# Normalised recurrent layer, then a scaled gated MLP, with residuals

A Trainium2 kernel in raw Bass, and a series of changes to it. Each change is traced through the code, then its result is given.

The sequence is cut into `NB` blocks of `T` steps for two batch rows; each block is normalised, transposed, projected to `u`, run through a recurrence, projected to `y`, normalised, and sent through `KI` gate/up/down chunks into `z`. TensorE works in the PSUM banks `wide` and `gate_up`; VectorE and ScalarE read those banks, GpSimd takes roots, residual sums and the low parts, and SP loads and stores. In each chunk `fuse` writes `fused`, `high_parts` copies it to `fused_hi`, `low_parts` forms `fused_lo`, and `down_products` consumes both, with `NF = 3` slots. Counting semaphores order the engines, while a `Timetable` built beforehand gives every job a place and `weave` merges each engine's strands by place. TensorE jobs added through `t.tensor` form one chain, so their program order is the order in which they are laid.

## The inputs

The reference program's inputs, by name, type and shape:

~~~text
L0_attn_x: float32 [2, 1024, 512]
L0_attn_W_in: float32 [1024, 512]
L0_attn_b_in: float32 [1024]
L0_attn_W_out: float32 [512, 1024]
L0_attn_b_out: float32 [512]
L0_attn_gamma: float32 [1024]
L0_attn_beta: float32 [1024]
L0_ffn_gate_w: float32 [512, 1536]
L0_ffn_up_w: float32 [512, 1536]
L0_ffn_down_w: float32 [1536, 512]
L0_ffn_gate_scale: float32 [1536]
L0_ffn_up_scale: float32 [1536]
L0_ffn_down_scale: float32 [512]
~~~

## The kernel

This version passes the check below. Parts that the changes do not touch are left out, as marked.

~~~python
from contextlib import ExitStack
from dataclasses import dataclass, field
import concourse.bass as bass
from concourse import mybir
P = 128
F32 = mybir.dt.float32
F32R = mybir.dt.float32r
I32 = mybir.dt.int32
ALU = mybir.AluOpType
ACT = mybir.ActivationFunctionType
AX_X = mybir.AxisListType.X
LN_EPS = 1e-5
EXPONENT_BITS = 0x7F800000
LEAST_NORMAL = 2.0 ** -6
ROUNDING_CONSTANT = 1.5 * 2.0 ** 20
E4M3FN_MAX = 448.0
HUGE = 1e38
def weave(*strands):
    waiting = []
    for strand in strands:
        place = next(strand, None)
        if place is not None:
            waiting.append([place, strand])
    while waiting:
        i = min(range(len(waiting)), key=lambda k: waiting[k][0])
        place = next(waiting[i][1], None)
        if place is None:
            waiting.pop(i)
# ... lines 29 to 41 left out
class Timetable:
    def __init__(self, last_step, two_chains_from):
        self.jobs = {}
        self.last_step = last_step
        self.two_chains_from = two_chains_from
        self.tensor_before = None
    def add(self, engine, name, steps, after, rank, two_ports=False, no_ports=False):
        self.jobs[name] = Job(engine, steps, list(after), rank, two_ports, no_ports)
    def tensor(self, name, steps, after, rank=0.0):
        after = list(after)
        if self.tensor_before is not None:
            after.append((self.tensor_before, 0.0))
        self.tensor_before = name
        self.add("tensor", name, steps, after, rank)
    def lay(self):
# ... lines 57 to 70 left out
        while len(begin) < len(self.jobs) or running:
# ... lines 72 to 80 left out
            for engine, names in open_jobs.items():
# ... lines 82 to 108 left out
                if engine == "gpsimd" and not job.no_ports:
                    pool_until = free[engine]
                if engine == "vector" and job.two_ports:
                    shared_until = now + 1.1
            tick += 1
            assert tick < 20000, [name for name in self.jobs if name not in begin][:8]
        return begin
U_STEPS, Y_STEPS, TRANSPOSE_STEPS, GATE_UP_STEPS, DOWN_STEPS, FIRST_U_STEPS, ROUND_STEPS = 7.0, 14.0, 1.0, 3.9, 1.9, 7.4, 2.8
ROOT_STEPS, NORM_STEPS, RESIDUAL_STEPS, LOW_STEPS = 1.7, 2.8, 2.8, 1.6
SIDE_STEPS = 0.95
BEHIND_TENSOR, BEHIND_SIDE, BEHIND_POOL = 1.0, 0.3, 0.5
ISSUE_STEPS, LOAD_STEPS, LOAD_LANDS = 1.0, 1.5, 7.0
ADD_ISSUE_STEPS, SETTLE_ISSUE_STEPS, SUM_STEPS, SUM_LANDS = 2.2, 1.9, 3.0, 6.0
ENGINE_FREE = {"tensor": -4.0, "vector": -18.0, "scalar": -1.5, "gpsimd": -20.0, "sync": -24.0, "dma": -9.5}
LAG = 3
DOWN_RANK, NEGATE_RANK, ISSUE_RANK, PEAK_RANK, FIRST_X1_RANK = 20.0, 0.0, -2.0, 150.0, -4.0
FIRST_Y_AT_CHUNK = 4
BETWEEN = {
    1: {2: "y023", 9: "y1", 11: "x0 x1", 13: "u0", 14: "u1", 15: "u2 t0 u3 t1 Y001"},
    2: {1: "y023", 7: "y1", 9: "x0 x1", 10: "u0", 12: "u1", 14: "u2", 15: "u3 t0 t1 Y0"},
    3: {5: "y1", 7: "x0 x1", 8: "u0", 9: "u1", 11: "u2", 14: "u3", 15: "Y001 t0 t1 Y023"},
    4: {3: "y101", 4: "y123", 6: "x0 x1", 7: "u0", 8: "u1", 9: "u2", 10: "u3", 14: "Y001", 15: "Y023 t0 t1 Y1"},
    5: {12: "t0", 13: "t1", 14: "Y001", 15: "Y023"},
    6: {4: "y1", 12: "t0 t1"},
}
GATE_UP_PIECES = 24
TENSOR_FIRST = 16
X2 = -1.2
X_BEHIND = 8.0
PEAKS_FROM = 60.0
WARM_PRODUCTS = 4
W_OUT_FROM, W_OUT_EVERY = 8.0, 6.0
TWO_CHAINS_FROM = 2
NG, NF = 2, 3
PACE = 1.05
def row_parts(kind, n, b, last):
    if kind == "x":
        return 4 if n >= TWO_CHAINS_FROM + 2 else 2
    if kind in ("z", "low"):
        return 2
    return 2 if n < 2 or (n, b) == (last, 1) else 4
def chunk_parts(p, last):
    return 2 if 1 <= p < last else 1
def by_transfer(i):
    return i >= 28 or i in (9, 13, 17, 21)
def transfer_pieces(i):
    return sum(by_transfer(k) for k in range(i))
def tensor_pieces(i):
    return i - transfer_pieces(i)
def timetable(NB, T, batch, KH, KI, NP, raw_before, bank_before, rounder_before, peaks_from):
    t = Timetable(NB * T, TWO_CHAINS_FROM * T)
    LAST = NB - 1
    TH = T // batch
    def side(engine, name, after, rank, steps=SIDE_STEPS, two_ports=False):
        t.add(engine, name, steps, after, rank, two_ports)
    def rank(n, k):
        return 100.0 * n + k
    def pair(*name):
        return [(*name, h) for h in range(2)]
    def rows(kind, name, n, b):
        return [(name, n, b, h) for h in range(row_parts(kind, n, b, LAST))]
    def tokens(name, p, i):
        return [(name, p, i, h) for h in range(chunk_parts(p, LAST))]
    def norm_x(n, after, k):
        for b in range(batch):
            for name in rows("x", "x_half", n, b):
                side("vector", name, after, k)
            side("vector", ("x_whole", n, b), [(v, 0.0) for v in rows("x", "x_half", n, b)], k)
            side("gpsimd", ("x_root", n, b), [(("x_whole", n, b), 0.2)], k, ROOT_STEPS)
            side("gpsimd", ("x_norm", n, b), [(("x_root", n, b), 0.0)], k, NORM_STEPS)
    def transpose_x(n, b, k):
        after = [(v, 0.2) for v in rows("y", "y_copy", n - 2, b)] if n >= 4 else []
        if n == 3:
            after = [(v, 0.2) for v in tokens("fuse", 0, KI - NG + b)]
        t.tensor(("t1", n, b), TRANSPOSE_STEPS, [(("x_norm", n, b), 0.2)] + after, k)
        for h in range(2):
            side("scalar", ("t1_copy", n, b, h), [(("t1", n, b), 0.5)], k)
    def project_u(n, m, k):
            after = [((*("t1_copy", n, b), h), 0.2) for b in range(batch) for h in range(2)]
            if m >= 2:
                after += [(("u_copy", n, m - 2, q), 0.2) for q in range(4)]
            t.tensor(("u", n, m), U_STEPS, after, k)
            for q in range(4):
                side("scalar", ("u_copy", n, m, q), [(("u", n, m), BEHIND_TENSOR)], k)
    def project_y(n, b, k, parts=range(4)):
        for part in parts:
            t.tensor(("y", n, b, part), Y_STEPS / 4,
# ... lines 196 to 209 left out
        else:
            for h in range(2):
                side("vector", ("residual", n, b, h), [(("y_norm", n, b, h), 0.2)], k, two_ports=True)
            summed = pair("residual", n, b)
        for h in range(row_parts("r", n, b, LAST)):
            side("vector", ("r_half", n, b, h), [(summed[h], BEHIND_POOL)], k)
        side("vector", ("r_whole", n, b), [(v, 0.0) for v in rows("r", "r_half", n, b)], k)
        side("gpsimd", ("r_root", n, b), [(("r_whole", n, b), 0.2)], k, ROOT_STEPS)
        for name in rows("r", "r_norm", n, b):
            side("vector", name, [(("r_root", n, b), BEHIND_POOL)], k, two_ports=True)
    def transpose_x1(n, b, after, k):
        t.tensor(("t2", n, b), TRANSPOSE_STEPS, [(v, 0.2) for v in rows("r", "r_norm", n, b)] + after, k)
        for h in range(2):
            side("scalar", ("x1_high", n, b, h), [(("t2", n, b), 0.5)], k)
        for name in rows("low", "x1_low", n, b):
            side("vector", name, [(("t2", n, b), 0.5)] + [(v, 0.4) for v in pair("x1_high", n, b)], k)
    def gate_up(p, i, after, k):
        if KI * p + i >= NG:
            after = after + [(v, 0.1) for v in tokens("fuse", *divmod(KI * p + i - NG, KI))]
        t.tensor(("gate_up", p, i), GATE_UP_STEPS, after, k)
        read = [(("down", *divmod(KI * p + i - NF, KI)), 0.1)] if KI * p + i >= NF else []
        side("scalar", ("gate", p, i), [(("gate_up", p, i), BEHIND_TENSOR)], k)
        for h in range(chunk_parts(p, LAST)):
            side("vector", ("fuse", p, i, h), [(("gate", p, i), BEHIND_SIDE)], k)
        side("scalar", ("high", p, i), [(v, BEHIND_SIDE) for v in tokens("fuse", p, i)] + read, k)
        side("gpsimd", ("low", p, i), [(("high", p, i), 0.1)], k, LOW_STEPS)
    def down(p, i, k, after=()):
        t.tensor(("down", p, i), DOWN_STEPS, [(("low", p, i), 0.1), *after], k)
    def norm_z(n, b, after, k, k_copy=None):
        for h in range(row_parts("z", n, b, LAST)):
            side("vector", ("z_copy", n, b, h), [(after, BEHIND_TENSOR)], k if k_copy is None else k_copy)
            side("vector", ("z_half", n, b, h), [(("z_copy", n, b, h), 0.0)], k)
        side("vector", ("z_whole", n, b), [(v, 0.0) for v in rows("z", "z_half", n, b)], k)
        side("gpsimd", ("z_root", n, b), [(("z_whole", n, b), 0.2)], k, ROOT_STEPS)
        if n < LAST:
            side("gpsimd", ("z_norm", n, b), [(("z_root", n, b), 0.0)], k, NORM_STEPS)
            done = [("z_norm", n, b)]
        else:
            for h in range(2):
                side("vector", ("z_norm", n, b, h), [(("z_root", n, b), BEHIND_POOL)], k, two_ports=True)
            done = pair("z_norm", n, b)
        if n < LAST or b < batch - 1:
            side("gpsimd", ("z_add", n, b), [(v, 0.2) for v in done], k, RESIDUAL_STEPS)
        else:
            for h in range(2):
                side("vector", ("z_add", n, b, h), [(v, 0.2) for v in done], k)
    def load(name, after, parts=1):
        t.add("sync", name, ISSUE_STEPS * parts, after, 0.0)
        t.add("dma", ("landed", *name), LOAD_STEPS * parts, [(name, 0.0)], 0.0)
        return [(("landed", *name), LOAD_LANDS)]
    def done(i):
        return [(("settled", i), SUM_LANDS)] if by_transfer(i) else [(v, 0.2) for v in pair("take", i)]
    def read(i):
        return [(("settled", i), SUM_LANDS)] if by_transfer(i) else [(("round", i), 0.3)]
    def unrounded(i):
        if by_transfer(i):
            return [(("summed", i), SUM_LANDS)] + [(v, 0.2) for v in pair("negate", i)]
        return [(("round", i), 0.3)]
    def converted(pieces):
        return [v for i in pieces for v in done(i)]
    def weights():
        before = {}
        def behind(strand, name):
            after = [(before[strand], 0.0)] if strand in before else []
            before[strand] = name
            return after
# ... lines 276 to 330 left out
    def next_x(n):
        x_landed[n] = load(("x_load", n), [(("t1", n - 1, b), X_BEHIND if n < 4 else 0.3) for b in range(batch)], parts=batch)
        norm_x(n, x_landed[n], rank(n - 1, 10) if n > 2 else X2)
    next_x(2)
# ... lines 335 to 338 left out
    project_u(2, 1, rank(1, 4))
    def split_next(p, tiles):
        for b in tiles:
            if p == 0:
                scaled = [(("take", i, h), 0.1) for i in range(NP) if not by_transfer(i) for h in range(2)]
            elif p < LAST - 1:
                scaled = [(v, 0.1) for v in rows("z", "z_copy", p - 1, b)]
            else:
                scaled = [(v, 0.1) for v in rows("y", "y_copy", p, b)]
            transpose_x1(p, b, scaled, rank(p, 6) if p > 1 else rank(p + 1, 5) if p > 0 else FIRST_X1_RANK)
    def lay_first(p, n):
        for m in range(2, KH // 2):
            split_next(0, [m - 2])
            project_u(n, m, rank(n - 1, 4))
        next_x(n + 1)
        low = [(v, 0.2) for b in range(batch) for v in rows("low", "x1_low", p, b)]
        for i in range(KI):
            after = list(low) if i == 0 else []
            if i % 4 == 0:
                after += converted(range(2 * i, 2 * i + 8))
            if i == 2:
                after += converted(i for i in range(NP) if not by_transfer(i))
            if i == FIRST_Y_AT_CHUNK:
                project_y(p + 1, 0, rank(n - 1, 6))
            gate_up(p, i, after, rank(n - 1, 7) + 0.1 * i)
            if i >= LAG:
                down(p, i - LAG, rank(n - 1, 7) + 0.1 * i, after=converted([GATE_UP_PIECES + i - LAG]))
        project_y(p + 1, 1, rank(n - 1, 6))
        for i in range(KI - LAG, KI):
            if i == KI - LAG:
                for b in range(batch):
                    transpose_x(3, b, rank(n, 0))
            if i == KI - 1:
                project_u(3, 0, rank(n, 4))
            down(p, i, rank(n - 1, 9), after=converted([GATE_UP_PIECES + i]))
        for m in range(1, KH // 2):
            if m == 2:
                split_next(1, [0])
            project_u(3, m, rank(n, 4))
        split_next(1, [1])
        project_y(2, 0, rank(n, 6), [0, 1])
    def lay_between(p, item):
        kind, number = item[0], int(item[1])
        parts = [int(c) for c in item[2:]] or range(4)
        if kind == "y":
            project_y(p + 1, number, rank(p + 1, 8), parts)
        elif kind == "Y":
            project_y(p + 2, number, rank(p + 2, 6), parts)
        elif kind == "x":
            transpose_x(p + 3, number, rank(p + 1, 0))
        elif kind == "u":
            project_u(p + 3, number, rank(p + 1, 4))
        elif kind == "t":
            split_next(p + 1, [number])
    lay_first(0, 2)
    for p in range(LAST):
        n = p + 2
        if p > 0:
            if n + 1 <= LAST:
                next_x(n + 1)
            for i in range(KI + LAG + 1):
                for item in BETWEEN[p].get(i, "").split():
                    lay_between(p, item)
                if i < KI:
                    low = [(v, 0.2) for b in range(batch) for v in rows("low", "x1_low", p, b)] if i == 0 else []
                    gate_up(p, i, low, rank(n - 1, 4.5) + 0.01 * i)
                if LAG <= i < KI + LAG:
                    down(p, i - LAG, rank(n - 1, 7 if i < KI else 9) + 0.1 * i)
        for b in range(batch):
            norm_z(p, b, ("down", p, KI - 1), rank(n - 1, 20) if p > 0 else rank(n, 30),
                   rank(n - 1, 5) if p > 0 else None)
        if n <= LAST:
            load(("x_res", n), [(("z_add", p, b), 0.2) for b in range(batch)], parts=batch)
    for i in range(KI):
        low = [(v, 0.2) for b in range(batch) for v in rows("low", "x1_low", LAST, b)] if i == 0 else []
        gate_up(LAST, i, low, rank(LAST, 4.5) + 0.01 * i)
        if i >= LAG:
            down(LAST, i - LAG, rank(NB, 7) + 0.1 * i)
    for i in range(KI - LAG, KI):
        down(LAST, i, rank(NB, 9))
    for b in range(batch):
        norm_z(LAST, b, ("down", LAST, KI - 1), rank(NB, 10 + b))
    last_piece = max(i for i in range(NP) if not by_transfer(i))
    for h in range(2):
        side("vector", ("second", h), [(v, 0.2) for v in pair("take", last_piece)], 90.0)
    t.jobs["down", 0, KI - 1].after.append((("guard", 3), 0.2))
    return t.lay()
HEAD = -60.0
FIRST = {"x_half": ((0, 1), (4, 5)), "x_whole": (2, 6), "x_norm": (7, 9), "t1": (20, 21), "t1_copy": (22, 23),
         "first_u": (26, 28, 30, 32), "first_u_copy": (29, 31, 33, 35)}
def recurrent_sandwich_kernel(nc, x, w_in_t, w_out_t, b_in, beta, gamma, b_out, gate_w, up_w, down_w,
# ... lines 430 to 433 left out
    KD = dim // P
    KH = hidden // P
    KI = inner // P
    T = 128
    NB = seq // T
    LAST = NB - 1
    CH = KH * batch
    RING = 2 * T
    TOK = batch * T
    HALF = dim // 2
    TH = T // batch
    QUADS = KH // 4
    MS = KH // 2
# ... lines 447 to 449 left out
    with ExitStack() as ctx:
        def sb(name, shape, dt=F32):
            return ctx.enter_context(nc.sbuf_tensor(name, shape, dt))
        def ps(name, shape):
            return ctx.enter_context(nc.psum_tensor(name, shape, F32))
        def sem(name):
            return ctx.enter_context(nc.semaphore(name))
# ... lines 457 to 479 left out
        NP = len(pieces)
# ... lines 481 to 496 left out
        OWN = 3
# ... lines 498 to 500 left out
        EARLY_RAW, LATE_RAW, EARLY = len(raw), len(raw) - 2 * batch, GATE_UP_PIECES
        raw_of = [i % EARLY_RAW if i < EARLY else (i - EARLY) % LATE_RAW for i in range(NP)]
        raw_use = [raw_of[:i].count(raw_of[i]) for i in range(NP)]
        def raw_before(i):
            return max((j for j in range(i) if raw_of[j] == raw_of[i]), default=None)
        NR = 4
# ... lines 507 to 510 left out
        def rounder_before(i):
            return max((j for j in range(i) if rounder_of[j] == rounder_of[i]), default=None)
# ... lines 513 to 531 left out
        def sums_into_raw(i):
            return sum(by_transfer(j) and raw_of[j] == raw_of[i] for j in range(i + 1))
        def bank_before(i):
            return max((j for j in bank_of if j < i and bank_of[j] == bank_of[i]), default=None)
# ... lines 536 to 596 left out
        def halves(h):
            return slice(h * HALF, (h + 1) * HALF)
        SPLIT = TWO_CHAINS_FROM * T
        def row_slice(kind, n, b, h):
            width = dim // row_parts(kind, n, b, LAST)
            return slice(h * width, (h + 1) * width)
        def row_pieces(kind, n, b):
            return range(row_parts(kind, n, b, LAST))
        def rows_through(kind, n, b, h=None):
            done = sum(row_parts(kind, m, c, LAST) for m in range(n + 1) for c in range(batch) if (m, c) < (n, b))
            return done + (row_parts(kind, n, b, LAST) if h is None else h + 1)
        def token_slice(p, h):
            width = TOK // chunk_parts(p, LAST)
            return slice(h * width, (h + 1) * width)
        def token_pieces(p):
            return range(chunk_parts(p, LAST))
        def chunks_through(chunk, h=None):
            p, i = divmod(chunk, KI)
            done = sum(KI * chunk_parts(q, LAST) for q in range(p)) + i * chunk_parts(p, LAST)
            return done + (chunk_parts(p, LAST) if h is None else h + 1)
        def wait_states(eng, steps):
            if steps <= SPLIT:
                eng.wait_ge(s_state, steps)
            else:
                for b in range(batch):
                    eng.wait_ge(s_state_of[b], steps - SPLIT)
        def wait_sums(eng, steps):
            if steps <= SPLIT:
                eng.wait_ge(s_preact, steps)
            else:
                for b in range(batch):
                    eng.wait_ge(s_preact_of[b], steps - SPLIT)
        def state_slots(n, b):
            first = (n * T + b * TH) % RING
            return slice(first, first + TH)
        def input_slots(first, last):
            if first % RING == 0:
                return [(0, 1, slice(RING - 1, RING)), (1, last - first - 1, slice(0, last - first - 1))]
            at = (first - 1) % RING
            return [(0, last - first, slice(at, at + last - first))]
        def x_normed(tile):
            return 2 * (tile + 1) if tile < batch else batch + tile + 1
        def z_normed(tile):
            return tile + 1 if tile < batch * LAST else 2 * (tile + 1) - batch * LAST
        def x1_bank(n, b):
            return wide[b] if n >= LAST - 1 else wide[2 + b]
        def x_bank(n, b):
            return wide[b] if n >= 4 else gate_up[b][:, :, :].rearrange("p v t -> p (v t)")
        def wait_rounded(eng, i):
            if by_transfer(i):
                eng.wait_ge(s_settled[raw_of[i]], 16 * sums_into_raw(i))
            else:
                eng.wait_ge(s_taken, 2 * tensor_pieces(i + 1))
        def wait_raw_read(eng, i):
            if by_transfer(i):
                eng.wait_ge(s_settled[raw_of[i]], 16 * sums_into_raw(i))
            else:
                eng.wait_ge(s_rounded, tensor_pieces(i + 1))
        def wait_constant_read(eng, i):
            if by_transfer(i):
                eng.wait_ge(s_summed[raw_of[i]], 16 * sums_into_raw(i))
                eng.wait_ge(s_negated, 2 * transfer_pieces(i + 1))
            else:
                eng.wait_ge(s_rounded, tensor_pieces(i + 1))
        def last_in_raw(r):
            return max(i for i in range(EARLY) if raw_of[i] == r)
        def last_in_rounder(r):
            return max(i for i in range(NP) if rounder_of[i] == r)
        def last_rounded_in(bank):
            return tensor_pieces(max(i for i in bank_of if bank_of[i] == bank) + 1)
# ... lines 667 to 690 left out
            def load_pieces():
                for i in range(NP):
                    yield at["raw", i]
                    before = raw_before(i)
                    if before is not None:
                        wait_raw_read(eng, before)
                    eng.dma_start(raw[raw_of[i]], pieces[i][0]).then_inc(s_raw_in[raw_of[i]], 16)
            def load_x(n):
                yield at["x_load", n]
                eng.wait_ge(s_t1, batch * n)
                for b in range(batch):
                    eng.dma_start(x_in[b:P:batch, :, :], x_blocks[n][b]).then_inc(s_x_in, 16)
# ... lines 703 to 720 left out
            def store(n):
                yield at["z_add", n, batch - 1] + 3
                eng.wait_ge(s_out_ready, batch * (n + 1))
                for b in range(batch):
                    eng.dma_start(out_blocks[n][b], z[b:P:batch, :, :]).then_inc(s_stored, 16)
# ... lines 726 to 739 left out
        def _(eng):
            def warm_up():
                yield HEAD
                eng.wait_ge(s_blank, 1)
                for _ in range(WARM_PRODUCTS):
                    eng.matmul(round_banks[0], fused[:, 0, 0:P], fused[:, 0:2, :].rearrange("p f t -> p (f t)"),
                               start=True, stop=True)
            def transpose_x():
                for n in range(NB):
                    for b in range(batch):
                        yield at["t1", n, b]
                        tile = n * batch + b
                        bank = x_bank(n, b)
                        if tile == 0:
                            eng.wait_ge(s_ident_in, 16)
                        eng.wait_ge(s_x_norm, x_normed(tile))
                        if n >= 3:
                            if n == 3:
                                eng.wait_ge(s_fused, chunks_through(KI - NG + b))
                            else:
                                eng.wait_ge(s_y_copied, rows_through("y", n - 2, b))
                        elif n > 0:
                            eng.wait_ge(s_x_norm_t, batch * (n - 1) + b + 1)
                        for k in range(KD):
                            ins = eng.transpose(bank[:, k * P:(k + 1) * P], x_in[:, b, k * P:(k + 1) * P],
                                                ident[:, :])
                        ins.then_inc(s_t1, 1)
            def project_first_u():
                for m in range(MS):
                    yield HEAD + FIRST["first_u"][m]
# ... lines 770 to 772 left out
                    for jj in range(2):
                        j = 2 * m + jj
                        for k in range(KD):
                            ins = eng.matmul(wide[m][:, jj * P:(jj + 1) * P],
                                             w_in_sb[:, k, j * P:(j + 1) * P], x_norm_t[:, k, 0:P],
                                             start=(k == 0), stop=(k == KD - 1))
# ... lines 779 to 791 left out
            def project_u():
                for n in range(1, NB):
                    for m in range(MS):
                        yield at["u", n, m]
                        bank = m % 2
                        if m == 0:
                            eng.wait_ge(s_x_norm_t, batch * (n + 1))
                        if m >= 2:
                            eng.wait_ge(s_u_rows, MS * (n - 1) + m - 1)
                        elif n == 1:
                            eng.wait_ge(s_first_u, MS + bank + 1)
                        elif n <= 3:
                            eng.wait_ge(s_y_copied, rows_through("y", n - 2, bank))
                        if n == 1 and m == 2:
                            eng.wait_ge(s_y_copied, rows_through("y", 0, 0))
                        for jj in range(2):
                            j = 2 * m + jj
                            for k in range(KD):
                                ins = eng.matmul(wide[bank][:, jj * TOK:(jj + 1) * TOK],
                                                 w_in_sb[:, k, j * P:(j + 1) * P], x_norm_t[:, k, :],
                                                 start=(k == 0), stop=(k == KD - 1))
                        ins.then_inc(s_u_psum, 1)
# ... lines 814 to 834 left out
            def transpose_x1():
                for n in range(NB):
                    for b in range(batch):
                        yield at["t2", n, b]
                        tile = n * batch + b
                        eng.wait_ge(s_x1_norm, rows_through("r", n, b))
                        if n == 0:
                            eng.wait_ge(s_taken, 2 * last_rounded_in(1 + b))
                        elif n < LAST - 1:
                            eng.wait_ge(s_z_scaled, rows_through("z", n - 1, b))
                        else:
                            eng.wait_ge(s_y_copied, rows_through("y", n, b))
                        for k in range(KD):
                            ins = eng.transpose(x1_bank(n, b)[:, k * P:(k + 1) * P], x1_norm[:, b, k * P:(k + 1) * P],
                                                ident[:, :])
                        ins.then_inc(s_t2, 1)
            def gate_up_products():
                for p in range(NB):
                    for i in range(KI):
# ... lines 854 to 862 left out
                        else:
                            eng.wait_ge(s_fused, chunks_through(chunk - NG))
                        for v, w_q in enumerate((gate_q, up_q)):
                            for k in range(KD):
# ... lines 867 to 871 left out
            def down_products():
                for p in range(NB):
                    for i in range(KI):
# ... lines 875 to 881 left out
                        for b in range(batch):
                            if i == 0:
                                if p < LAST - 1:
                                    eng.wait_ge(s_x1_lo, batch * p + b + 1)
                                else:
                                    eng.wait_ge(s_z_scaled, rows_through("z", p - 1, b))
                            for part in (fused_hi, fused_lo):
                                ins = eng.matmul(wide[2 + b][:, :], part[:, f, b * P:(b + 1) * P], down_q[:, i, :],
                                                 start=(i == 0 and part is fused_hi),
                                                 stop=(i == KI - 1 and part is fused_lo))
                            if i == KI - 1:
                                ins.then_inc(s_z_psum, 1)
                        if i < KI - 1:
                            ins.then_inc(s_down, 1)
            def round_weights():
                for i in bank_of:
# ... lines 898 to 913 left out
        def _(eng):
            def clear():
                yield HEAD
                eng.memset(warm[:, :], 0.0).then_inc(s_warm, 1)
                eng.memset(fused[:, 0:2, :], 0.0).then_inc(s_blank, 1)
                eng.memset(factors, 0.0).then_inc(s_cleared, 1)
                eng.memset(pairs[:, RING - 1, :, 0], 0.0).then_inc(s_cleared, 1)
            def prepare_bias():
                yield HEAD + 3
                eng.wait_ge(s_small_in, 48)
                eng.tensor_tensor(u_bias[:, :], cols[:, 0, :], cols[:, 1, :], ALU.add).then_inc(s_bias, 1)
                eng.wait_ge(s_cleared, 2)
                for b in range(batch):
                    eng.tensor_copy(factors[:, b * KH:(b + 1) * KH, 1], cols[:, 2, :]).then_inc(s_bias, 1)
            def prepare_second_chain():
                yield at["second", 0]
                eng.wait_ge(s_taken, 2 * last_rounded_in(0))
                eng.memset(factors_of[1][:, :, 0], 0.0).then_inc(s_second, 1)
                yield at["second", 1]
                eng.tensor_copy(factors_of[1][:, :, 1], cols[:, 2, :]).then_inc(s_second, 1)
# ... lines 934 to 960 left out
            def part_stats(w, src, n, b, h):
                eng.bn_stats(stats[w][:, b, h, :], src[:, b, row_slice(w, n, b, h)]).then_inc(s_stats[w], 1)
            def whole_stats(w, n, b):
                eng.wait_ge(s_stats[w], rows_through(w, n, b))
                eng.bn_aggr(mean_var[w][:, b, :], stats[w][:, b, 0:row_parts(w, n, b, LAST), :].rearrange(
                    "p h s -> p (h s)")).then_inc(s_mv[w], 1)
# ... lines 967 to 982 left out
            def copy_y(b):
                for n in range(NB):
                    for h in row_pieces("y", n, b):
# ... lines 986 to 991 left out
                        eng.tensor_tensor(y[:, b, cols_of], wide[b][:, cols_of], b_out_rows[:, cols_of],
                                          ALU.add).then_inc(s_y_copied, 1)
            def measure_y(b):
                for n in range(NB):
                    for h in row_pieces("y", n, b):
                        yield at["y_half", n, b, h]
                        eng.wait_ge(s_y_copied, rows_through("y", n, b, h))
                        part_stats("y", y, n, b, h)
                    yield at["y_whole", n, b]
                    whole_stats("y", n, b)
# ... lines 1002 to 1010 left out
            def add_last_residual():
                b = batch - 1
                for h in range(2):
                    yield at["residual", LAST, b, h]
                    eng.wait_ge(s_y_norm, rows_through("y", LAST, b, h))
                    if h == 0:
                        eng.wait_ge(s_x_res_in, 16 * batch * NB)
                    eng.tensor_tensor(x_res[LAST % 2][:, b, halves(h)], y[:, b, halves(h)],
                                      x_res[LAST % 2][:, b, halves(h)], ALU.add).then_inc(s_x1, 1)
# ... lines 1020 to 1028 left out
            def normalize_x1(b):
                for n in range(NB):
                    tile = n * batch + b
                    for h in row_pieces("r", n, b):
                        cols_of = row_slice("r", n, b, h)
                        yield at["r_norm", n, b, h]
                        if h == 0:
                            eng.wait_ge(s_rstd["r"], tile + 1)
                            if n > 0:
                                eng.wait_ge(s_t2, tile - batch + 1)
                            else:
                                wait_raw_read(eng, last_in_raw(OWN + 2 * batch + b))
                        eng.tensor_scalar(x1_norm[:, b, cols_of], x_res[n % 2][:, b, cols_of],
                                          mean_var["r"][:, b, 0:1], rstd["r"][:, b:b + 1],
                                          ALU.subtract, ALU.mult).then_inc(s_x1_norm, 1)
            def low_x1(b):
                for n in range(NB):
                    parts = row_parts("low", n, b, LAST)
                    for h in range(parts):
                        yield at["x1_low", n, b, h]
                        ks = slice(h * KD // parts, (h + 1) * KD // parts)
                        if h == 0:
                            eng.wait_ge(s_x1_hi, 2 * (n * batch + b + 1))
                            if n == 0:
                                for r in range(batch):
                                    wait_constant_read(eng, last_in_rounder(NR + r))
                        ins = eng.tensor_tensor(x1_lo[:, ks, b * P:(b + 1) * P],
                                                x1_bank(n, b)[:, row_slice("low", n, b, h)].rearrange(
                                                    "p (k t) -> p k t", t=P),
                                                x1_hi[:, ks, b * P:(b + 1) * P].bitcast(F32), ALU.subtract)
                    ins.then_inc(s_x1_lo, 1)
            def fuse():
                for p in range(NB):
                    for i in range(KI):
                        chunk, f = KI * p + i, i % NF
                        for h in token_pieces(p):
                            ts = token_slice(p, h)
                            yield at["fuse", p, i, h]
                            if chunk == 0:
                                eng.wait_ge(s_scales_in, 32)
                            eng.wait_ge(s_gated, chunk + 1)
                            if h == 0 and chunk >= NF:
                                eng.wait_ge(s_fused_lo, chunk - NF + 1)
                            eng.scalar_tensor_tensor(out=fused[:, f, ts], in0=gate_up[i % NG][:, 1, ts],
                                                     scalar=up_scale_cols[:, i:i + 1], in1=gated[:, f, ts],
                                                     op0=ALU.mult, op1=ALU.mult).then_inc(s_fused, 1)
            def scale_z(b):
                for n in range(NB):
                    for h in row_pieces("z", n, b):
                        cols_of = row_slice("z", n, b, h)
                        yield at["z_copy", n, b, h]
                        if h == 0:
                            eng.wait_ge(s_z_psum, n * batch + b + 1)
                            if n > 0:
                                eng.wait_ge(s_stored, 16 * batch * n)
                        eng.tensor_tensor(z[:, b, cols_of], wide[2 + b][:, cols_of], down_scale_rows[:, cols_of],
                                          ALU.mult).then_inc(s_z_scaled, 1)
            def measure_z(b):
                for n in range(NB):
                    for h in row_pieces("z", n, b):
                        yield at["z_half", n, b, h]
                        eng.wait_ge(s_z_scaled, rows_through("z", n, b, h))
                        part_stats("z", z, n, b, h)
                    yield at["z_whole", n, b]
                    whole_stats("z", n, b)
# ... lines 1094 to 1155 left out
        def _(eng):
            def warm_up():
                yield HEAD
                eng.wait_ge(s_warm, 1)
                eng.activation(warm[:, 0:1], warm[:, 1:2], ACT.Silu)
                eng.wait_ge(s_bias, 1)
            def sign_identity():
                yield HEAD
                eng.wait_ge(s_ident_in, 16)
                eng.copy(signed_ident[:, 0, :], ident[:, :]).then_inc(s_signed_ident, 1)
                eng.mul(signed_ident[:, 1, :], ident[:, :], -1.0).then_inc(s_signed_ident, 1)
            def copy_x():
# ... lines 1168 to 1226 left out
            def high_x1():
                for n in range(NB):
                    for b in range(batch):
                        for h in range(2):
# ... lines 1231 to 1236 left out
                            eng.copy(x1_hi[:, ks, b * P:(b + 1) * P],
                                     x1_bank(n, b)[:, halves(h)].rearrange("p (k t) -> p k t", t=P)).then_inc(s_x1_hi, 1)
            def gates():
                for p in range(NB):
                    for i in range(KI):
                        yield at["gate", p, i]
                        chunk = KI * p + i
                        if chunk == 0:
                            eng.wait_ge(s_scales_in, 32)
                        eng.wait_ge(s_gate_up, chunk + 1)
                        eng.activation(gated[:, i % NF, :], gate_up[i % NG][:, 0, :], ACT.Silu,
                                       scale=gate_scale_cols[:, i:i + 1]).then_inc(s_gated, 1)
            def high_parts():
                for p in range(NB):
                    for i in range(KI):
                        chunk, f = KI * p + i, i % NF
                        yield at["high", p, i]
                        eng.wait_ge(s_fused, chunks_through(chunk))
                        if i >= NF:
                            eng.wait_ge(s_down, (KI - 1) * p + i - NF + 1)
                        elif p > 0 and i < NF - 1:
                            eng.wait_ge(s_down, (KI - 1) * p - (NF - 2) + i)
                        elif p > 0:
                            eng.wait_ge(s_z_psum, batch * p)
                        eng.copy(fused_hi[:, f, :], fused[:, f, :]).then_inc(s_fused_hi, 1)
            def take_weights():
                for i in bank_of:
                    for h in range(2):
                        yield at["take", i, h]
                        if h == 0:
                            eng.wait_ge(s_rounded, tensor_pieces(i + 1))
                        eng.copy(pieces[i][1][:, halves(h)], round_banks[bank_of[i]][:, halves(h)]).then_inc(s_taken, 1)
            def negate_constants():
                for i in range(NP):
# ... lines 1271 to 1281 left out
        def _(eng):
            def prepare():
                yield HEAD
                eng.memset(minus_half[:, :], -0.5).then_inc(s_minus_half, 1)
                eng.wait_ge(s_minus_half, 1)
            def roots(w, b, where):
                for n in range(NB):
# ... lines 1289 to 1294 left out
                    eng.tensor_tensor(rstd[w][:, b:b + 1], var_eps[w][:, b:b + 1], minus_half[:, 0:1],
                                      ALU.pow).then_inc(s_rstd[w], 1)
            def normalize(w, rows, n, b, done):
                tile = n * batch + b
                eng.wait_ge(s_mv[w], tile + 1)
# ... lines 1300 to 1305 left out
            def normalize_x(b):
                for n in range(1, NB):
                    yield at["x_norm", n, b]
                    normalize("x", x_in, n, b, s_x_norm)
            def normalize_z(b):
                for n in range(LAST):
                    yield at["z_norm", n, b]
                    normalize("z", z, n, b, s_z_norm)
            def add_residual(b):
                for n in range(NB if b < batch - 1 else LAST):
                    yield at["residual", n, b]
                    eng.wait_ge(s_y_norm, rows_through("y", n, b))
                    eng.wait_ge(s_x_res_in, 16 * batch * (n + 1))
                    eng.tensor_tensor(x_res[n % 2][:, b, :], y[:, b, :], x_res[n % 2][:, b, :], ALU.add).then_inc(s_x1, 1)
            def add_x1(b):
                for n in range(NB if b < batch - 1 else LAST):
                    yield at["z_add", n, b]
                    eng.wait_ge(s_z_norm, z_normed(n * batch + b))
                    eng.tensor_tensor(z[:, b, :], z[:, b, :], x_res[n % 2][:, b, :], ALU.add).then_inc(s_out_ready, 1)
            def low_parts():
                for p in range(NB):
                    for i in range(KI):
                        yield at["low", p, i]
                        f = i % NF
                        eng.wait_ge(s_fused_hi, KI * p + i + 1)
                        eng.tensor_tensor(fused_lo[:, f, :], fused[:, f, :],
                                          fused_hi[:, f, :].bitcast(F32), ALU.subtract).then_inc(s_fused_lo, 1)
            def add_constants():
                for i in range(NP):
                    if not by_transfer(i):
                        continue
                    yield at["add", i]
                    eng.wait_ge(s_raw_in[raw_of[i]], 16 * (raw_use[i] + 1))
                    eng.wait_ge(s_constant, i + 1)
                    eng.dma_start(raw[raw_of[i]], rounders[rounder_of[i]].bitcast(F32),
                                  accum_op=ALU.add).then_inc(s_summed[raw_of[i]], 16)
# ... lines 1342 to 1354 left out
def kernel(**inputs):
# ... lines 1356 to 1360 left out
    def columns(v):
        return _np.ascontiguousarray(v.reshape(-1, P).T)
# ... lines 1363 to 1380 left out
    args = [nc.dram_tensor(name, v.shape, _mybir.dt.from_np(v.dtype), kind="ExternalInput").ap()
            for name, v in arrays.items()]
    shape = a["L0_attn_x"].shape
    args.append(nc.dram_tensor("out", shape, _mybir.dt.float32, kind="ExternalOutput").ap())
# ... lines 1385 to 1388 left out
~~~

## The check

Each version is built for the chip and then run in the instruction-level simulator with its race detector on. The run must end, and the outputs must be finite and agree with the reference within bounds. A version can fail by a data race (a PSUM bank conflict among them), a semaphore race, a deadlock, NaN or inf, wrong values, a read of memory that it has not written, or a refusal by the build. The simulator fills memory that was never written with NaN and refuses most reads of bytes that still belong to an earlier tile.

## Change 1, to the kernel above

~~~diff
--- before.py
+++ after.py
@@ -125,11 +125,11 @@
 FIRST_Y_AT_CHUNK = 4
 BETWEEN = {
     1: {2: "y023", 9: "y1", 11: "x0 x1", 13: "u0", 14: "u1", 15: "u2 t0 u3 t1 Y001"},
-    2: {1: "y023", 7: "y1", 9: "x0 x1", 10: "u0", 12: "u1", 14: "u2", 15: "u3 t0 t1 Y0"},
-    3: {5: "y1", 7: "x0 x1", 8: "u0", 9: "u1", 11: "u2", 14: "u3", 15: "Y001 t0 t1 Y023"},
-    4: {3: "y101", 4: "y123", 6: "x0 x1", 7: "u0", 8: "u1", 9: "u2", 10: "u3", 14: "Y001", 15: "Y023 t0 t1 Y1"},
+    2: {1: "y023", 6: "y1", 8: "x0 x1", 9: "u0", 11: "u1", 14: "u2", 15: "u3 t0 t1 Y0"},
+    3: {4: "y1", 6: "x0 x1", 7: "u0", 9: "u1", 11: "u2", 14: "u3", 15: "Y001 t0 t1 Y023"},
+    4: {2: "y101", 3: "y123", 5: "x0 x1", 6: "u0", 7: "u1", 9: "u2", 10: "u3", 14: "Y001", 15: "Y023 t0 t1 Y1"},
     5: {12: "t0", 13: "t1", 14: "Y001", 15: "Y023"},
-    6: {4: "y1", 12: "t0 t1"},
+    6: {1: "y101", 2: "y123", 13: "t0", 14: "t1"},
 }
 GATE_UP_PIECES = 24
 TENSOR_FIRST = 16
@@ -148,7 +148,7 @@
         return 2
     return 2 if n < 2 or (n, b) == (last, 1) else 4
 def chunk_parts(p, last):
-    return 2 if 1 <= p < last else 1
+    return 1
 def by_transfer(i):
     return i >= 28 or i in (9, 13, 17, 21)
 def transfer_pieces(i):
@@ -1327,7 +1327,7 @@
                     for i in range(KI):
                         yield at["low", p, i]
                         f = i % NF
-                        eng.wait_ge(s_fused_hi, KI * p + i + 1)
+                        eng.wait_ge(s_fused_hi, chunks_through(KI * p + i))
                         eng.tensor_tensor(fused_lo[:, f, :], fused[:, f, :],
                                           fused_hi[:, f, :].bitcast(F32), ALU.subtract).then_inc(s_fused_lo, 1)
             def add_constants():
~~~

The change moves products to other chunk steps in `BETWEEN`, makes `chunk_parts` always return 1, and states the `s_fused_hi` wait in `low_parts` through `chunks_through`. Two things are to be checked: whether the new tensor order still lets every reader of `wide` finish before its bank is rewritten, without a circular wait, and whether `chunks_through(KI * p + i)` equals the increments `high_parts` has made by that chunk.

`GATE_UP_PIECES = 24`, two pieces a chunk, gives `KI = 12`. In blocks 2, 3 and 4 the edited rows list the same items in the same sequence, first `y`, `x0 x1` and `u0` to `u3`, then the `t` and `Y` items in each row's old order, at other steps; block 6 cuts `y1` into parts 0,1 and 2,3. The succession of writers in `wide[0]` and `wide[1]` is therefore unchanged, and so is every wait between them.

`transpose_x` waits for `rows_through("y", n - 2, b)`, whose `y` parts stand earlier in the row or in the row before; `u0` waits for `batch * (n + 1)` on `s_x_norm_t`, raised after `x0 x1`. In blocks 2 to 4 `t0 t1` stay at step 15, behind the last `down` at step 14. In block 6 they wait for `y` of block 7, laid by step 2. None of these counts comes from a later product.

With `chunk_parts` equal to 1, `chunks_through(KI * p + i)` is `KI * p + i + 1`. `high_parts` issues one incrementing copy per chunk, so it has raised exactly that count by its own chunk.

Verdict: it passes the check.

Result: the version passed the check.

## Change 2, to the kernel above

This one passes the check and is taken as given; a later change starts from it.

~~~diff
--- before.py
+++ after.py
@@ -148,7 +148,7 @@
         return 2
     return 2 if n < 2 or (n, b) == (last, 1) else 4
 def chunk_parts(p, last):
-    return 2 if 1 <= p < last else 1
+    return 1
 def by_transfer(i):
     return i >= 28 or i in (9, 13, 17, 21)
 def transfer_pieces(i):
@@ -231,8 +231,8 @@
         side("scalar", ("gate", p, i), [(("gate_up", p, i), BEHIND_TENSOR)], k)
         for h in range(chunk_parts(p, LAST)):
             side("vector", ("fuse", p, i, h), [(("gate", p, i), BEHIND_SIDE)], k)
-        side("scalar", ("high", p, i), [(v, BEHIND_SIDE) for v in tokens("fuse", p, i)] + read, k)
-        side("gpsimd", ("low", p, i), [(("high", p, i), 0.1)], k, LOW_STEPS)
+            side("scalar", ("high", p, i, h), [(("fuse", p, i, h), BEHIND_SIDE)] + read, k)
+        side("gpsimd", ("low", p, i), [(v, 0.1) for v in tokens("high", p, i)], k, LOW_STEPS)
     def down(p, i, k, after=()):
         t.tensor(("down", p, i), DOWN_STEPS, [(("low", p, i), 0.1), *after], k)
     def norm_z(n, b, after, k, k_copy=None):
@@ -1250,15 +1250,19 @@
                 for p in range(NB):
                     for i in range(KI):
                         chunk, f = KI * p + i, i % NF
-                        yield at["high", p, i]
-                        eng.wait_ge(s_fused, chunks_through(chunk))
-                        if i >= NF:
-                            eng.wait_ge(s_down, (KI - 1) * p + i - NF + 1)
-                        elif p > 0 and i < NF - 1:
-                            eng.wait_ge(s_down, (KI - 1) * p - (NF - 2) + i)
-                        elif p > 0:
-                            eng.wait_ge(s_z_psum, batch * p)
-                        eng.copy(fused_hi[:, f, :], fused[:, f, :]).then_inc(s_fused_hi, 1)
+                        for h in token_pieces(p):
+                            ts = token_slice(p, h)
+                            yield at["high", p, i, h]
+                            eng.wait_ge(s_fused, chunks_through(chunk, h))
+                            if h > 0:
+                                pass
+                            elif i >= NF:
+                                eng.wait_ge(s_down, (KI - 1) * p + i - NF + 1)
+                            elif p > 0 and i < NF - 1:
+                                eng.wait_ge(s_down, (KI - 1) * p - (NF - 2) + i)
+                            elif p > 0:
+                                eng.wait_ge(s_z_psum, batch * p)
+                            eng.copy(fused_hi[:, f, ts], fused[:, f, ts]).then_inc(s_fused_hi, 1)
             def take_weights():
                 for i in bank_of:
                     for h in range(2):
@@ -1327,7 +1331,7 @@
                     for i in range(KI):
                         yield at["low", p, i]
                         f = i % NF
-                        eng.wait_ge(s_fused_hi, KI * p + i + 1)
+                        eng.wait_ge(s_fused_hi, chunks_through(KI * p + i))
                         eng.tensor_tensor(fused_lo[:, f, :], fused[:, f, :],
                                           fused_hi[:, f, :].bitcast(F32), ALU.subtract).then_inc(s_fused_lo, 1)
             def add_constants():
~~~

## Change 3, on top of change 1

~~~diff
--- before.py
+++ after.py
@@ -124,10 +124,10 @@
 DOWN_RANK, NEGATE_RANK, ISSUE_RANK, PEAK_RANK, FIRST_X1_RANK = 20.0, 0.0, -2.0, 150.0, -4.0
 FIRST_Y_AT_CHUNK = 4
 BETWEEN = {
-    1: {2: "y023", 9: "y1", 11: "x0 x1", 13: "u0", 14: "u1", 15: "u2 t0 u3 t1 Y001"},
+    1: {2: "y023", 8: "y1", 10: "x0 x1", 11: "u0", 13: "u1", 14: "u2", 15: "t0 u3 t1 Y001"},
     2: {1: "y023", 6: "y1", 8: "x0 x1", 9: "u0", 11: "u1", 14: "u2", 15: "u3 t0 t1 Y0"},
-    3: {4: "y1", 6: "x0 x1", 7: "u0", 9: "u1", 11: "u2", 14: "u3", 15: "Y001 t0 t1 Y023"},
-    4: {2: "y101", 3: "y123", 5: "x0 x1", 6: "u0", 7: "u1", 9: "u2", 10: "u3", 14: "Y001", 15: "Y023 t0 t1 Y1"},
+    3: {3: "y1", 5: "x0 x1", 6: "u0", 8: "u1", 10: "u2", 14: "u3", 15: "Y001 t0 t1 Y023"},
+    4: {1: "y101", 2: "y123", 3: "x0 x1", 4: "u0", 5: "u1", 6: "u2", 7: "u3", 14: "Y001", 15: "Y023 t0 t1 Y1"},
     5: {12: "t0", 13: "t1", 14: "Y001", 15: "Y023"},
     6: {1: "y101", 2: "y123", 13: "t0", 14: "t1"},
 }
@@ -148,7 +148,7 @@
         return 2
     return 2 if n < 2 or (n, b) == (last, 1) else 4
 def chunk_parts(p, last):
-    return 1
+    return 2 if 1 <= p < last else 1
 def by_transfer(i):
     return i >= 28 or i in (9, 13, 17, 21)
 def transfer_pieces(i):
@@ -1327,7 +1327,7 @@
                     for i in range(KI):
                         yield at["low", p, i]
                         f = i % NF
-                        eng.wait_ge(s_fused_hi, chunks_through(KI * p + i))
+                        eng.wait_ge(s_fused_hi, KI * p + i + 1)
                         eng.tensor_tensor(fused_lo[:, f, :], fused[:, f, :],
                                           fused_hi[:, f, :].bitcast(F32), ALU.subtract).then_inc(s_fused_lo, 1)
             def add_constants():
~~~

The change moves products in `BETWEEN` for three blocks, returns `chunk_parts` to two pieces for middle blocks, and makes `low_parts` wait for `KI * p + i + 1` on `s_fused_hi`. Two things are to be checked: whether `high_parts` increments `s_fused_hi` exactly once per chunk when `fuse` runs in two pieces, and whether the earlier `x` and `u` products find their `wide` banks already read.

`high_parts` is untouched: for each chunk it waits `eng.wait_ge(s_fused, chunks_through(chunk))`, which in a middle block counts both pieces of `fuse`, then issues one copy of the whole slot with `.then_inc(s_fused_hi, 1)`. Through chunk `KI * p + i` it has made `KI * p + i + 1` increments, whatever the number of pieces, and that is the threshold now written in `low_parts`. Each low part therefore waits for its own chunk and for no later one.

For blocks 4 to 7 `x_bank` is `wide[b]`, last filled by `y` of block `n - 2`. `transpose_x` waits for `rows_through("y", n - 2, b)`, all pieces of that copy, and in each edited row the `y` items still stand before `x0 x1`. `u0` then waits for `batch * (n + 1)` on `s_x_norm_t`, both tiles of its block, so `wide[0]` and `wide[1]` are read; `u2` and `u3` wait on `s_u_rows` for the product two before. In block 1 `u2` at step 14 still follows `u0` and `u1`, and `t0` at 15 still follows the last `down`.

Verdict: it passes the check.

Result: the version passed the check.

## Change 4, on top of change 2

This one passes the check and is taken as given; a later change starts from it.

~~~diff
--- before.py
+++ after.py
@@ -124,12 +124,12 @@
 DOWN_RANK, NEGATE_RANK, ISSUE_RANK, PEAK_RANK, FIRST_X1_RANK = 20.0, 0.0, -2.0, 150.0, -4.0
 FIRST_Y_AT_CHUNK = 4
 BETWEEN = {
-    1: {2: "y023", 9: "y1", 11: "x0 x1", 13: "u0", 14: "u1", 15: "u2 t0 u3 t1 Y001"},
-    2: {1: "y023", 7: "y1", 9: "x0 x1", 10: "u0", 12: "u1", 14: "u2", 15: "u3 t0 t1 Y0"},
-    3: {5: "y1", 7: "x0 x1", 8: "u0", 9: "u1", 11: "u2", 14: "u3", 15: "Y001 t0 t1 Y023"},
-    4: {3: "y101", 4: "y123", 6: "x0 x1", 7: "u0", 8: "u1", 9: "u2", 10: "u3", 14: "Y001", 15: "Y023 t0 t1 Y1"},
+    1: {2: "y023", 8: "y1", 10: "x0 x1", 11: "u0", 13: "u1", 14: "u2", 15: "t0 u3 t1 Y001"},
+    2: {1: "y023", 6: "y1", 8: "x0 x1", 9: "u0", 11: "u1", 14: "u2", 15: "u3 t0 t1 Y0"},
+    3: {3: "y1", 5: "x0 x1", 6: "u0", 8: "u1", 10: "u2", 14: "u3", 15: "Y001 t0 t1 Y023"},
+    4: {1: "y101", 2: "y123", 3: "x0 x1", 4: "u0", 5: "u1", 6: "u2", 7: "u3", 14: "Y001", 15: "Y023 t0 t1 Y1"},
     5: {12: "t0", 13: "t1", 14: "Y001", 15: "Y023"},
-    6: {4: "y1", 12: "t0 t1"},
+    6: {1: "y101", 2: "y123", 13: "t0", 14: "t1"},
 }
 GATE_UP_PIECES = 24
 TENSOR_FIRST = 16
@@ -140,15 +140,15 @@
 W_OUT_FROM, W_OUT_EVERY = 8.0, 6.0
 TWO_CHAINS_FROM = 2
 NG, NF = 2, 3
-PACE = 1.05
+PACE = 1.1
 def row_parts(kind, n, b, last):
     if kind == "x":
         return 4 if n >= TWO_CHAINS_FROM + 2 else 2
-    if kind in ("z", "low"):
-        return 2
-    return 2 if n < 2 or (n, b) == (last, 1) else 4
+    if kind == "z":
+        return 4 if n < last else 2
+    return 2 if n == 0 or (n, b) == (last, 1) else 4
 def chunk_parts(p, last):
-    return 1
+    return 2 if 1 <= p < last else 1
 def by_transfer(i):
     return i >= 28 or i in (9, 13, 17, 21)
 def transfer_pieces(i):
@@ -221,7 +221,7 @@
         t.tensor(("t2", n, b), TRANSPOSE_STEPS, [(v, 0.2) for v in rows("r", "r_norm", n, b)] + after, k)
         for h in range(2):
             side("scalar", ("x1_high", n, b, h), [(("t2", n, b), 0.5)], k)
-        for name in rows("low", "x1_low", n, b):
+        for name in rows("r", "x1_low", n, b):
             side("vector", name, [(("t2", n, b), 0.5)] + [(v, 0.4) for v in pair("x1_high", n, b)], k)
     def gate_up(p, i, after, k):
         if KI * p + i >= NG:
@@ -351,7 +351,7 @@
             split_next(0, [m - 2])
             project_u(n, m, rank(n - 1, 4))
         next_x(n + 1)
-        low = [(v, 0.2) for b in range(batch) for v in rows("low", "x1_low", p, b)]
+        low = [(v, 0.2) for b in range(batch) for v in rows("r", "x1_low", p, b)]
         for i in range(KI):
             after = list(low) if i == 0 else []
             if i % 4 == 0:
@@ -400,18 +400,18 @@
                 for item in BETWEEN[p].get(i, "").split():
                     lay_between(p, item)
                 if i < KI:
-                    low = [(v, 0.2) for b in range(batch) for v in rows("low", "x1_low", p, b)] if i == 0 else []
+                    low = [(v, 0.2) for b in range(batch) for v in rows("r", "x1_low", p, b)] if i == 0 else []
                     gate_up(p, i, low, rank(n - 1, 4.5) + 0.01 * i)
                 if LAG <= i < KI + LAG:
                     down(p, i - LAG, rank(n - 1, 7 if i < KI else 9) + 0.1 * i)
         for b in range(batch):
             norm_z(p, b, ("down", p, KI - 1), rank(n - 1, 20) if p > 0 else rank(n, 30),
-                   rank(n - 1, 5) if p > 0 else None)
+                   rank(n - 1, 5) if 1 <= p < LAST - 2 else None)
         if n <= LAST:
             load(("x_res", n), [(("z_add", p, b), 0.2) for b in range(batch)], parts=batch)
     for i in range(KI):
-        low = [(v, 0.2) for b in range(batch) for v in rows("low", "x1_low", LAST, b)] if i == 0 else []
-        gate_up(LAST, i, low, rank(LAST, 4.5) + 0.01 * i)
+        low = [(v, 0.2) for b in range(batch) for v in rows("r", "x1_low", LAST, b)] if i == 0 else []
+        gate_up(LAST, i, low, rank(NB, 7) + 0.1 * i)
         if i >= LAG:
             down(LAST, i - LAG, rank(NB, 7) + 0.1 * i)
     for i in range(KI - LAG, KI):
@@ -641,7 +641,7 @@
         def x1_bank(n, b):
             return wide[b] if n >= LAST - 1 else wide[2 + b]
         def x_bank(n, b):
-            return wide[b] if n >= 4 else gate_up[b][:, :, :].rearrange("p v t -> p (v t)")
+            return wide[b] if n >= 3 else gate_up[b][:, :, :].rearrange("p v t -> p (v t)")
         def wait_rounded(eng, i):
             if by_transfer(i):
                 eng.wait_ge(s_settled[raw_of[i]], 16 * sums_into_raw(i))
@@ -754,10 +754,7 @@
                             eng.wait_ge(s_ident_in, 16)
                         eng.wait_ge(s_x_norm, x_normed(tile))
                         if n >= 3:
-                            if n == 3:
-                                eng.wait_ge(s_fused, chunks_through(KI - NG + b))
-                            else:
-                                eng.wait_ge(s_y_copied, rows_through("y", n - 2, b))
+                            eng.wait_ge(s_y_copied, rows_through("y", n - 2, b))
                         elif n > 0:
                             eng.wait_ge(s_x_norm_t, batch * (n - 1) + b + 1)
                         for k in range(KD):
@@ -1043,7 +1040,7 @@
                                           ALU.subtract, ALU.mult).then_inc(s_x1_norm, 1)
             def low_x1(b):
                 for n in range(NB):
-                    parts = row_parts("low", n, b, LAST)
+                    parts = row_parts("r", n, b, LAST)
                     for h in range(parts):
                         yield at["x1_low", n, b, h]
                         ks = slice(h * KD // parts, (h + 1) * KD // parts)
@@ -1053,7 +1050,7 @@
                                 for r in range(batch):
                                     wait_constant_read(eng, last_in_rounder(NR + r))
                         ins = eng.tensor_tensor(x1_lo[:, ks, b * P:(b + 1) * P],
-                                                x1_bank(n, b)[:, row_slice("low", n, b, h)].rearrange(
+                                                x1_bank(n, b)[:, row_slice("r", n, b, h)].rearrange(
                                                     "p (k t) -> p k t", t=P),
                                                 x1_hi[:, ks, b * P:(b + 1) * P].bitcast(F32), ALU.subtract)
                     ins.then_inc(s_x1_lo, 1)
~~~

## Change 5, on top of change 4

~~~diff
--- before.py
+++ after.py
@@ -641,7 +641,7 @@
         def x1_bank(n, b):
             return wide[b] if n >= LAST - 1 else wide[2 + b]
         def x_bank(n, b):
-            return wide[b] if n >= 3 else gate_up[b][:, :, :].rearrange("p v t -> p (v t)")
+            return wide[b] if n >= 4 else gate_up[b][:, :, :].rearrange("p v t -> p (v t)")
         def wait_rounded(eng, i):
             if by_transfer(i):
                 eng.wait_ge(s_settled[raw_of[i]], 16 * sums_into_raw(i))
@@ -754,7 +754,10 @@
                             eng.wait_ge(s_ident_in, 16)
                         eng.wait_ge(s_x_norm, x_normed(tile))
                         if n >= 3:
-                            eng.wait_ge(s_y_copied, rows_through("y", n - 2, b))
+                            if n == 3:
+                                eng.wait_ge(s_fused, chunks_through(KI - NG + b))
+                            else:
+                                eng.wait_ge(s_y_copied, rows_through("y", n - 2, b))
                         elif n > 0:
                             eng.wait_ge(s_x_norm_t, batch * (n - 1) + b + 1)
                         for k in range(KD):
@@ -1050,7 +1053,7 @@
                                 for r in range(batch):
                                     wait_constant_read(eng, last_in_rounder(NR + r))
                         ins = eng.tensor_tensor(x1_lo[:, ks, b * P:(b + 1) * P],
-                                                x1_bank(n, b)[:, row_slice("r", n, b, h)].rearrange(
+                                                x1_bank(n, b)[:, row_slice("low", n, b, h)].rearrange(
                                                     "p (k t) -> p k t", t=P),
                                                 x1_hi[:, ks, b * P:(b + 1) * P].bitcast(F32), ALU.subtract)
                     ins.then_inc(s_x1_lo, 1)
~~~

The change returns the `x` transpose of block 3 to the `gate_up` banks behind an `s_fused` wait, and slices the bank in `low_x1` by kind `"low"`. Two things are to be checked: whether `gate_up[b]` has been read by `gates` and `fuse` when that transpose writes it, and whether `row_slice("low", n, b, h)` covers the same columns as `ks`.

`gates` reads `gate_up[i % NG][:, 0, :]` and `fuse` reads `[:, 1, ts]` after `s_gated` reaches `chunk + 1`, so a finished `fuse` means both readers are done. `GATE_UP_PIECES = 24` at two pieces a chunk gives `KI = 12`; the last chunks of block 0 in `gate_up[0]` and `gate_up[1]` are 10 and 11, and `KI - NG + b` names exactly these. Block 0 has one piece per chunk, so the waits are 11 and 12.

`lay_first` lays all twelve `gate_up` products, and `down` through chunk 8, ahead of `transpose_x(3, b)`, so the count needs no later product. The copies out are covered too: `project_u(3, 0)` waits for `batch * (n + 1)`, 8, on `s_x_norm_t`, and stands before block 1's first `gate_up`. In block 3 `u0` and `u1` also wait on `s_y_copied` for `y` of block 1, so `wide[0]` and `wide[1]` need no wait in that transpose.

In `row_parts` of the version it starts from, `"low"` matches neither `"x"` nor `"z"` and reaches the same last line as `"r"`. The width is `dim // parts` with the same 2 or 4 parts that cut `ks`, so bank columns and `ks` name the same `P`-wide groups.

Verdict: it passes the check.

Result: the version passed the check.

## Change 6, to the kernel above

~~~diff
--- before.py
+++ after.py
@@ -1327,7 +1327,7 @@
                     for i in range(KI):
                         yield at["low", p, i]
                         f = i % NF
-                        eng.wait_ge(s_fused_hi, KI * p + i + 1)
+                        eng.wait_ge(s_fused_hi, chunks_through(KI * p + i))
                         eng.tensor_tensor(fused_lo[:, f, :], fused[:, f, :],
                                           fused_hi[:, f, :].bitcast(F32), ALU.subtract).then_inc(s_fused_lo, 1)
             def add_constants():
~~~

The change replaces the `s_fused_hi` threshold in `low_parts`, `KI * p + i + 1`, with `chunks_through(KI * p + i)`. Two things are to be checked: whether `high_parts` raises `s_fused_hi` to that threshold by the end of each chunk for every block, and whether `s_fused_lo` still advances in time for `fuse` to reuse slot `f` of `fused`.

`high_parts` makes one copy per chunk, each ending in `.then_inc(s_fused_hi, 1)`. Through chunk `KI + i`, in block 1, the count is `KI + i + 1`. `chunk_parts` is 1 for block 0 and 2 for block 1, so `chunks_through(KI + i)` is `KI + 2 * i + 2`. Block 0 agrees, but in block 1 the low part of chunk `KI + i` now needs the high copy of chunk `KI + 2 * i + 1`: `KI + 1`, `KI + 3`, then `KI + 5`.

`fuse` of a chunk waits for `chunk - NF + 1` on `s_fused_lo`, with `NF = 3`. Chunks `KI + 1` and `KI + 3` need at most `KI + 1` there, so the first two low parts of block 1 run and the count reaches `KI + 2`. `fuse` of chunk `KI + 5` needs `KI + 3`, the low part of chunk `KI + 2`. That low part waits for `KI + 6` on `s_fused_hi`, the high copy of chunk `KI + 5`, which waits on `s_fused` for that same `fuse`. The circle is closed, and `down` of chunk `KI + 2` never gets its low operand.

Verdict: it deadlocks.

Result: the version deadlocked.

~~~text
DeadlockException: Deadlock detected!
simulate(): machine quiescent with 58 timeline(s) still parked — deadlock:
  core 0 I-1065: parked on DeviceAcquire { device: Engine { engine: PE, component: WAIT_STAGE }, role: OTHER, parts: DeviceParts { mask: 65535, mode: 0 } }
  core 0 I-1065: parked on SemWait { wait: SyncWait { sync_type: semaphore, id: 196, ant_name: Some("s_fused_lo"), wait_mode: sem_ge_imm, wait_value: Some(15), wait_reg: None }, receive_overhead_ns: 29 }
  core 0 I-1066: parked on DeviceAcquire { device: Engine { engine: PE, component: WAIT_STAGE }, role: OTHER, parts: DeviceParts { mask: 65535, mode: 0 } }
  core 0 I-1067: parked on DeviceAcquire { device: Engine { engine: PE, component: WAIT_STAGE }, role: OTHER, parts: DeviceParts { mask: 65535, mode: 0 } }
[cut]
~~~
